# A change to a kernel

A Trainium2 kernel in raw Bass. Each change is traced through the code before it is run; then its result is given, and at the end why.

## The inputs

From the reference program:

~~~python
kernel_name = 'mk_recurrent_d2_jaxref_r8_d492d1'
~~~

The reference program's inputs, by name, type and shape:

~~~text
L0_attn_x: float32 [16, 256, 128]
L0_attn_A: float32 [64, 64]
L0_attn_Bw: float32 [64, 128]
L0_attn_Bb: float32 [64]
L0_attn_Cw: float32 [128, 64]
L0_attn_Cb: float32 [128]
L0_attn_Dw: float32 [128, 128]
L0_attn_Db: float32 [128]
L0_attn_W_ih: float32 [384, 128]
L0_attn_b_ih: float32 [384]
L0_attn_W_hh: float32 [384, 128]
L0_attn_b_hh: float32 [384]
L0_attn_proj_w: float32 [128, 128]
L0_attn_proj_b: float32 [128]
L0_attn_gate_w: float32 [2, 128]
L0_attn_gate_b: float32 [2]
L0_ffn_Wr: float32 [128, 8]
L0_ffn_W1: float32 [8, 128, 512]
L0_ffn_b1: float32 [8, 512]
L0_ffn_W2: float32 [8, 512, 128]
L0_ffn_b2: float32 [8, 128]
L1_attn_wq: float32 [1024, 128]
L1_attn_bq: float32 [1024]
L1_attn_wk: float32 [1024, 128]
L1_attn_bk: float32 [1024]
L1_attn_wv: float32 [1024, 128]
L1_attn_bv: float32 [1024]
L1_attn_wo: float32 [128, 1024]
L1_attn_bo: float32 [128]
L1_ffn_router_w: float32 [160, 128]
L1_ffn_expert_bias: float32 [160]
L1_ffn_w_gate: float32 [160, 64, 128]
L1_ffn_w_down: float32 [160, 128, 64]
L1_ffn_w_gate_shared: float32 [64, 128]
L1_ffn_w_down_shared: float32 [128, 64]
~~~

## The kernel

This version passes the check below. Parts that the changes do not touch are left out, as marked.

~~~python
from contextlib import ExitStack
import numpy as np
import concourse.bass as bass
from concourse import mybir
ALU = mybir.AluOpType
ACT = mybir.ActivationFunctionType
F32 = mybir.dt.float32
BF16 = mybir.dt.bfloat16
I32 = mybir.dt.int32
F32R = mybir.dt.float32r
U8 = mybir.dt.uint8
AX_X = mybir.AxisListType.X
P = 128
B, T = 16, 256
NTOK = B * T
NT = NTOK // P
NG = NTOK // 512
E0, F0 = 8, 512
# ... lines 19 to 24 stand in the diff
STEPS_ROUTING = 16
STEPS_RESIDENT = 0
EPS = 1e-5
HEADS, HD = 16, 64
PAIRS = HEADS // 2
E1, TOPK1, F1 = 160, 8, 64
SLOT_TILES = -(-(NTOK * TOPK1 // P + E1 // 2) // 8) * 8
# ... lines 32 to 36 left out
        self.sem, self.n = sem, 0
# ... lines 38 to 41 left out
def build(nc, x, gin_w, half_w, misc_w, cols, rows, b2, w1, b1, w2,
          attn_w, attn_cols, attn_rows, router, router_row, w_gate, w_down, shared_gate, shared_down,
          jcols, sel_w, iotas, out):
    with ExitStack() as ctx:
        def sb(name, shape, dt=F32):
            return ctx.enter_context(nc.sbuf_tensor(name, shape, dt))
        def bank(name):
            return ctx.enter_context(nc.psum_tensor(name, [P, 512], F32))
# ... lines 50 to 56 stand in the diff
        ln_sq = sb("ln_sq", [P, NT])
        ln_std = sb("ln_std", [P, NT])
        ln_rstd = sb("ln_rstd", [P, NT])
        eps_col = sb("eps_col", [P, 1])
        misc = sb("misc", [P, 612])
        ident, upper, ones = misc[:, 0:128], misc[:, 128:256], misc[:, 256:384]
        dwT, desc, rgT = misc[:, 384:512], misc[:, 512:520], misc[:, 520:530]
        slot_base = misc[:, 530:546]
        spare = misc[:, 546:610]
# ... lines 66 to 68 left out
        def sb(name, shape, dt=F32, stack=layer0):
            return stack.enter_context(nc.sbuf_tensor(name, shape, dt))
# ... lines 71 to 75 left out
        gin_bias = sb("gin_bias", [P, 4])
        gin = sb("gin", [P, 4, B, T])
# ... lines 78 to 94 stand in the diff
        th_zv = sb("th_zv", [P, 2, 16])
        cand = sb("cand", [P, 16])
# ... lines 97 to 105 left out
        x_all = x_tok[:, :, :].rearrange("p n d -> p (n d)")
        scr = second[:, :, :].rearrange("p n d -> p (n d)")
        scr2 = hist_s[:, :, :].rearrange("p b t -> p (b t)")
        layer0.close()
        def sb(name, shape, dt=F32):
            return ctx.enter_context(nc.sbuf_tensor(name, shape, dt))
# ... lines 112 to 116 left out
        w_high1 = under("w_high1", NTOK, [P, 2 * HEADS * HD], F32R)
# ... lines 118 to 123 left out
        w_high0 = under("w_high0", NTOK // 2, [P, 2 * HEADS * HD], F32R)
        att = sb("att", [P, NT, P])
        att_flat = att[:, :, :].rearrange("p n d -> p (n d)")
        w_qk_high = [w_high0[:, :], w_high1[:, :]]
        hsT = gate1[:, 0:NTOK]
# ... lines 129 to 135 stand in the diff
        place8 = sb("place8", [P, NT, TOPK1])
        slot = sb("slot", [P, NT, TOPK1], I32)
        w8 = sb("w8", [P, NT, TOPK1])
        top8 = sb("top8", [P, NT, TOPK1])
        pair_row = sb("pair_row", [1, 4 * P], U8)
# ... lines 141 to 149 stand in the diff
        rT = small[:, 0:E1]
        cnt_f, cnt_inc, cnt_even, first_odd = (small[:, E1 + E1 // 2 * k:E1 + E1 // 2 * (k + 1)] for k in range(4))
        sel_f = small[:, E1:E1 + 63]
        cnt_i = small[:, 3 * E1:3 * E1 + E1 // 2].bitcast(I32)
# ... lines 154 to 162 left out
        def sb(name, shape, dt=F32, stack=attn_stack):
            return stack.enter_context(nc.sbuf_tensor(name, shape, dt))
        xb = sb("xb", [P, 2 * P])
        xr = sb("xr", [P, 2, T], F32R)
        qT = sb("qT", [P, 2, 2, T], F32R)
        kT = sb("kT", [P, 2, 2, T], F32R)
# ... lines 169 to 177 stand in the diff
        attn_stack.close()
        def sb(name, shape, dt=F32):
            return ctx.enter_context(nc.sbuf_tensor(name, shape, dt))
        slots_x = xn_tok[:, 0:16, :].rearrange("p (u h s) d -> p u h (s d)", u=2, h=2)
# ... lines 182 to 189 left out
        ps_t = [bank("ps_t0"), bank("ps_t1")]
        ps_r, ps_n, ps_zv, ps_rows = ps_rec[0], ps_rec[1], ps_t[0], ps_t[1]
        ps_qk, ps_v, ps_s, ps_ctx, ps_o = ps_rec[0], ps_rec[1], ps_up, ps_t[0], ps_t[1]
# ... lines 193 to 213 left out
        zeroed0 = sem("zeroed0")
# ... lines 215 to 217 left out
        scattered0 = [sem("scattered0_even"), sem("scattered0_odd")]
        gathered0 = [sem("rows0_gathered_even"), sem("rows0_gathered_odd")]
        rnn_ready = sem("rnn_ready")
# ... lines 221 to 228 left out
        x0_in = sem("x0_in")
        x0_turned = sem("x0_turned")
# ... lines 231 to 236 stand in the diff
        dve_step = sem("dve_step")
        silu_th = sem("silu_th")
# ... lines 239 to 300 left out
             "down1_done", "y_out", "y_stored"))
        recip_done = sem("recip_done")
# ... lines 303 to 310 stand in the diff
        @block.sync
        def _(sp):
            xd = x.rearrange("(n p) d -> p n d", p=P)
            for c in range(4):
                sp.dma_start(x_tok[:, 8 * c:8 * c + 8, :], xd[:, 8 * c:8 * c + 8, :]).then_inc(x_loaded[c], 16)
            sp.wait_ge(cleared, 1)
            for c in range(4):
                sp.wait_ge(x_loaded[c], 16)
            sp.wait_ge(consts_loaded, 16 * 7)
# ... lines 320 to 328 stand in the diff
                    .then_inc(x0_in, 16)
# ... lines 330 to 342 stand in the diff
                sp.dma_start(dst, src).then_inc(consts_loaded, 16)
            sp.wait_ge(y_ready, NG)
            sp.wait_ge(zeroed, 16 * (SLOTS // 1024))
            for dst, src in ((aw[:, :, :], attn_w.rearrange("p (k n) -> p k n", k=4)),
                             (acols[:, :, :], attn_cols.rearrange("p (k n) -> p k n", k=2)),
                             (sg_w[:, :], shared_gate), (sd_w[:, :], shared_down),
                             (arows[:, :], attn_rows.partition_broadcast(P))):
                sp.dma_start(dst, src).then_inc(attn_loaded, 16)
            sp.wait_ge(x1_ready, NG)
# ... lines 352 to 355 left out
            sp.dma_start(par_dram.rearrange("(p c) -> p c", p=P), tile_edge[:, :]).then_inc(table_stored, 16)
# ... lines 357 to 366 left out
            def load_slots(it, h, u):
                sp.dma_start(slots_x[:, u, h, :].rearrange("p (s d) -> p s d", d=P),
                             xs_dram[bass.ds(it * 1024 + h * 512, 512), :].rearrange("(s p) d -> p s d", p=P)) \
                    .then_inc(x_in[h][u], 16)
            def store_rows(it, h):
                sp.wait_ge(y_out[h], it + 2)
                sp.dma_start(ys_dram[bass.ds(it * 1024 + h * 512, 512), :].rearrange("(s p) d -> p s d", p=P),
# ... lines 374 to 386 left out
            for h in range(2):
                sp.sem_inc(y_stored[h], 16)
# ... lines 389 to 397 left out
            for g in range(NG):
                sp.wait_ge(y1_done, g + 2)
                sp.dma_start(outd[:, 4 * g:4 * g + 4, :], x_tok[:, 4 * g:4 * g + 4, :]).then_inc(stored, 16)
            sp.wait_ge(stored, 16 * NG)
# ... lines 402 to 407 left out
        def _(pool):
            nc.gpsimd.memset(zeros[:, :], 0.0).then_inc(cleared, 1)
            def load_expert(e):
                pool.dma_start(w1_sb[:, e % 2, :], w1[e]).then_inc(w1_loaded[e % 2], 16)
                pool.dma_start(w2_sb[:, e % 2, :, :], w2[e].rearrange("(c p) d -> p c d", p=P)) \
                    .then_inc(w2_loaded[e % 2], 16)
            load_expert(0)
            load_expert(1)
            pool.wait_ge(xn_ready, 4)
            pool.wait_ge(cleared, 1)
# ... lines 418 to 424 stand in the diff
                    pool.wait_ge(rnn_ready, STEPS_ROUTING + n * 6 // 5 - 2)
                for k in range(2):
# ... lines 427 to 447 stand in the diff
                pool.wait_ge(y_used, g + 1)
# ... lines 449 to 453 left out
            nc.gpsimd.tensor_tensor(w_low[:, :], w_qk, w_qk_high[0].bitcast(F32), ALU.subtract).then_inc(w_split, 1)
            pool.wait_ge(zeroed, 16 * (SLOTS // 1024))
            for n in range(NT):
                pool.wait_ge(slots_ready, n // 8 + 1)
                for k in range(TOPK1):
# ... lines 459 to 462 left out
                    nc.gpsimd.indirect_dma_start(xs_dram, bass.IndirectOffsetOnAxis(ap=slot[:, n, k:k + 1], axis=0),
                                                 xn_tok[:, n, :], None).then_inc(scattered[k % 2], 16)
            for h in range(2):
                pool.wait_ge(y_stored[h], 16 * (NBODY + 1))
            for i in range(NT * TOPK1):
                if i >= 16:
                    pool.wait_ge(acc1_used, i - 15)
                    if i % 2 == 0:
                        pool.wait_ge(tr_done, 2 * HB * PAIRS + (i - 16) // 2)
                if i >= 3:
                    pool.wait_ge(gathered[(i - 3) % 16], 16 * ((i - 3) // 16 + 1))
                nc.gpsimd.indirect_dma_start(rows_g[:, i % 16, :], None, ys_dram,
                                             bass.IndirectOffsetOnAxis(
                                                 ap=slot[:, i // TOPK1, i % TOPK1:i % TOPK1 + 1], axis=0)) \
                    .then_inc(gathered[i % 16], 16)
        @block.scalar
        def _(act):
# ... lines 480 to 484 left out
            act.dma_start(b2_sb[:, :], b2.partition_broadcast(P)).then_inc(consts_loaded, 16)
# ... lines 486 to 493 stand in the diff
                nc.scalar.activation(ln_std[:, :], ln_sq[:, :], ACT.Sqrt, bias=eps_col[:, :], scale=1.0 / P) \
# ... lines 495 to 499 left out
            def gin_out(g):
                act.wait_ge(turned, g + 1)
                nc.scalar.copy(xnT[:, 512 * g:512 * g + 512], ps_t[g % 2][:, :]).then_inc(xnT_ready, 1)
# ... lines 503 to 509 left out
            for c in range(4):
                square(0, scr2, c)
                if c == 0:
                    nc.scalar.activation(ln_rstd[:, NT - 1:NT], eps_col[:, :], ACT.Sqrt)
# ... lines 514 to 517 left out
            for g in (NG - 2, NG - 1):
# ... lines 519 to 530 left out
            def rows_out(g):
                act.wait_ge(x0_turned, g + 1)
                nc.scalar.copy(slots0_xT[:, :], ps_rows[:, 0:256]).then_inc(x0T_ready, 1)
            def unit(e, g):
                for j, chunks in enumerate(((0,), (1, 2), (3,), ())):
                    step(STEPS_BEFORE + g * 4 + j)
                    for c in chunks:
                        act.wait_ge(up_ready, g * 4 + c + 1)
                        if c >= 2:
                            act.wait_ge(down_done, g * 4 + c - 1)
                        nc.scalar.activation(h_sb[:, c % 2, :], ps_up[c % 2][:, 0:256], ACT.Gelu,
                                             bias=b1_sb[:, bass.ds(e * 4 + c, 1)]).then_inc(gelu_ready, 1)
                rows_out(g + 1)
            act.wait_ge(consts_loaded, 16 * 7)
            nc.scalar.activation(h_sb[:, 0, 0:16], ident[:, 0:16], ACT.Gelu)
            with act.Fori(0, STEPS_BEFORE // 4) as u:
# ... lines 547 to 549 left out
            with act.Fori(0, E0) as e:
                with act.Fori(0, UNITS0) as i:
                    unit(e, e * UNITS0 + i)
            with act.Fori((STEPS_BEFORE + STEPS_MOE) // 4, T // 4) as u:
                for j in range(4):
                    step(u * 4 + j)
            for g in range(NG):
# ... lines 557 to 561 left out
                if g < 4:
                    act.wait_ge(acc_final, 8 * g + 8)
                    nc.scalar.activation(sil[:, 1024 * g:1024 * g + 1024],
                                         xn_tok[:, 8 * g:8 * g + 8, :].rearrange("p n d -> p (n d)"), ACT.Tanh,
# ... lines 566 to 573 left out
            for g in range(NG):
                act.wait_ge(turned, NG + g + 1)
                nc.scalar.copy(xnT[:, 512 * g:512 * g + 512], ps_t[g % 2][:, :]).then_inc(xnT_ready, 1)
# ... lines 577 to 580 left out
            nc.scalar.mul(acols[:, 0, :], acols[:, 0, :], HD ** -0.5).then_inc(wq_scaled, 1)
# ... lines 582 to 586 left out
            def copy_inputs(b, x):
                nc.scalar.activation(xb[:, :], xnT[:, bass.ds((b % B) * T, T)], ACT.Identity).then_inc(xb_ready, 1)
            def inputs_high(b, x):
                nc.scalar.activation(xr[:, 0, :], xnT[:, bass.ds((b % B) * T, T)], ACT.Identity).then_inc(xr_high, 1)
            def qk_out(p, j, x, waits):
# ... lines 592 to 594 left out
                nc.scalar.activation(qT[:, j % 2, 0, :], ps_qk[:, 0:T], ACT.Identity, bias=acols[:, 0, j:j + 1])
                nc.scalar.activation(kT[:, j % 2, 0, :], ps_qk[:, T:2 * T], ACT.Identity, bias=acols[:, 1, j:j + 1]) \
# ... lines 597 to 603 left out
            def gate_y1(m):
                act.wait_ge(acc1_used, m * 32)
                act.wait_ge(y1_done, m)
                nc.scalar.activation(th_y.rearrange("p (n d) -> p n d", d=P), xn_tok[:, bass.ds(m * 4 - 4, 4), :],
# ... lines 608 to 613 left out
            def exps(p, j, a, waits):
# ... lines 615 to 617 left out
                for i in range(2):
                    nc.scalar.activation(probs[:, a, i, :], ps_s[a][:, T * i:T * i + T], ACT.Exp,
                                         bias=negmax[:, a, i:i + 1],
                                         accum_out=sums[:, j % 4, i, a:a + 1]).then_inc(exp_done, 1)
            def attend(b, x, first):
                for j in range(PAIRS):
                    p = b * PAIRS + j
                    early = first and j == 0
                    qk_out(p + 1, (j + 1) % PAIRS, x, not early)
                    if j == PAIRS - 2:
                        inputs_high(b + 1, x)
                    if j == PAIRS - 1:
# ... lines 630 to 641 left out
            def attend_half(b0, x):
# ... lines 643 to 646 left out
                if x:
                    act.wait_ge(q_mm, b0 * PAIRS + 1 + 2 * x)
# ... lines 649 to 651 left out
                qk_out(b0 * PAIRS, 0, x, False)
# ... lines 653 to 655 left out
                rsums_out((b0 + HB) * PAIRS - 1, True)
                probs_out((b0 + HB) * PAIRS - 1, 1, True)
# ... lines 658 to 661 left out
            act.sem_inc(y_out[0], 1)
# ... lines 663 to 665 left out
            def rows0_out(it):
                act.wait_ge(down1_done[0], it + 1)
                act.wait_ge(y_stored[0], 16 * (it + 1))
                nc.scalar.copy(slots_y[:, 0, :], ps_t[0][:, :]).then_inc(y_out[0], 1)
# ... lines 670 to 681 left out
            for g in range(NG):
# ... lines 683 to 686 left out
            gate_y1(NG)
        @block.tensor
        def _(pe):
            pe.wait_ge(consts_loaded, 16 * 7)
            def turn(g, layer=0):
                pe.wait_ge(xn_ready, 4 * layer + g // 2 + 1)
# ... lines 693 to 699 stand in the diff
                if g + 1 < NG:
                    turn(g + 1)
                pe.wait_ge(xnT_ready, g + 1)
                for k, dst in enumerate((ps_up[0][:, :], ps_up[1][:, :], ps_y[:, 0, :], ps_y[:, 1, :])):
                    if g:
                        pe.wait_ge(gin_act if k < 2 else gin_dve, 2 * (g - 1) + k % 2 + 1)
                    nc.tensor.matmul(dst, ginw[:, 128 * k:128 * k + 128], xnT[:, 512 * g:512 * g + 512],
# ... lines 707 to 711 left out
            last.then_inc(logits_ready, 1)
            def rank_sums(k):
# ... lines 714 to 720 stand in the diff
            def input_r(t):
                nc.tensor.matmul(ps_r[:, 0:16], ident, gin[:, 0, :, t], start=True, stop=False, skip_group_check=True)
            def input_zv(t):
                nc.tensor.matmul(ps_zv[:, 0:32], ident, gin[:, 1:3, :, t], start=True, stop=False,
                                 skip_group_check=True)
            def step(t, early=None, late=None):
                pe.wait_ge(rnn_ready, t + 1)
# ... lines 728 to 746 left out
            def turn_rows(g):
                pe.wait_ge(x0_in, 16 * (g + 1))
# ... lines 749 to 755 stand in the diff
                    pe.wait_ge(x0T_ready, g + 1)
                    pe.wait_ge(w1_loaded[wbuf], 16 * (ep + 1))
# ... lines 758 to 761 left out
            def down(g, ep, wbuf, j):
                pe.wait_ge(gelu_ready, g * 4 + j + 1)
                if j == 0:
                    pe.wait_ge(w2_loaded[wbuf], 16 * (ep + 1))
                    pe.wait_ge(y0_out, g + 1)
# ... lines 767 to 770 left out
                last.then_inc(down_done, 1)
            def unit(g, ep, wbuf):
# ... lines 773 to 775 left out
                t = STEPS_BEFORE + g * 4
# ... lines 777 to 781 left out
            pe.wait_ge(gin_act, 2 * NG)
            pe.wait_ge(gin_dve, 2 * NG)
            pe.wait_ge(rnn_ready, 1)
# ... lines 785 to 795 left out
            with pe.Fori(STEPS_ROUTING // 4, STEPS_BEFORE // 4) as u:
# ... lines 797 to 799 left out
            with pe.Fori(0, E0 // 2) as ep:
                for half in range(2):
                    with pe.Fori(0, UNITS0) as i:
                        unit((ep * 2 + half) * UNITS0 + i, ep, half)
            with pe.Fori((STEPS_BEFORE + STEPS_MOE) // 4, T // 4) as u:
                for j in range(4):
                    step(u * 4 + j)
            pe.wait_ge(rnn_ready, T + 1)
            pe.wait_ge(ssm_ready, T + 1)
            pe.wait_ge(x0T_ready, UNITS0 * E0 + 1)
            for g in range(NG):
# ... lines 811 to 813 left out
                for n in range(4 * g, 4 * g + 4):
                    b, h = n // 2, n % 2
                    ssm, rnn = (bank[:, 128 * (n % 4):128 * (n % 4) + 128] for bank in (ps_up[g % 2], ps_t[g % 2]))
# ... lines 817 to 821 left out
            for g in range(NG):
# ... lines 823 to 825 left out
            for n in range(NT):
                pe.wait_ge(xnT_ready, NG + n // 4 + 1)
# ... lines 828 to 843 left out
            for n in range(NT):
                dst = (ps_rec[n % 2])[:, 0:E1]
                if n >= 2:
                    pe.wait_ge(place_read, n - 1)
                nc.tensor.matmul(dst, tiles_ahead[:, n:n + 1].to_broadcast([65, P]), tile_tot, start=True, stop=False)
                nc.tensor.matmul(dst, upper_b, chosen[:, n, :], start=False, stop=True).then_inc(place_mm, 1)
            pe.wait_ge(place_read, NT)
            def three_passes(dst, left, right):
                for k, (a_, b_) in enumerate(((0, 0), (0, 1), (1, 0))):
                    last = nc.tensor.matmul(dst, left[a_], right[b_], start=(k == 0), stop=(k == 2))
# ... lines 854 to 874 left out
            def both_scores(j):
                for i in range(2):
                    for k, (a_, b_) in enumerate(((0, 0), (0, 1), (1, 0))):
# ... lines 878 to 884 left out
            def turn_probs(h, p, a, waits):
# ... lines 886 to 888 left out
                for kc in range(2):
                    for i in range(2):
                        last = nc.tensor.transpose(ps_y[:, a, T * kc + P * i:T * kc + P * i + P],
                                                   probs[:, a, i, P * kc:P * kc + P], ident)
                last.then_inc(tr_done, 1)
            def turn_rsums(p, last_v):
                pe.wait_ge(recip_done, p + 1)
                pe.wait_ge(v_ready, last_v)
                for i in range(2):
                    last = nc.tensor.transpose(ps_v[:, T + P * i:T + P * i + P],
                                               rsums[:, i, :, :].rearrange("p a d -> p (a d)"), ident)
# ... lines 900 to 921 left out
            def attend(b, x, first):
                for j in range(PAIRS):
# ... lines 924 to 932 left out
                    if not (first and j < 2):
                        project(p - 2, (j - 2) % PAIRS, None if first else b)
                    if not early:
                        pe.wait_ge(rsumsT_ready, p)
                    v_mm_(b + (j + 1) // PAIRS, (j + 1) % PAIRS, p + 1, x)
                    if not early:
                        values(p - 1, (j - 1) % PAIRS, x, not (first and j == 1))
                    turn_probs(p * 2, p, 0, not early)
                    qk_mm(b + (j + 2) // PAIRS, (j + 2) % PAIRS, p + 2, x)
            words = pair_row[:, :].bitcast(I32)
            def turn_slots(i, u, h):
                pe.wait_ge(x_in[h][u % 2], 16 * (i + u // 2 + 1))
                for s in range(4):
                    last = nc.tensor.transpose(ps_rec[h][:, P * s:P * s + P], slots_x[:, u % 2, h, P * s:P * s + P], ident)
# ... lines 947 to 949 left out
            def load_word(it, h):
                pe.reg_mov(last_word[h], next_word[h])
                pe.reg_load(next_word[h], words[0:1, bass.ds(it * 2 + h, 1)])
# ... lines 953 to 957 left out
            def up1(it, h):
                pairs = pairs_of(next_word[h])
                pe.wait_ge(xT_ready[h], it + 1)
                for s in range(4):
                    last = nc.tensor.matmul(ps_up[h][:, P * s:P * s + P], slots_xT[:, h, P * s:P * s + P],
                                            gate1[:, bass.ds(pairs[s] * P, P)], start=True, stop=True)
                last.then_inc(up1_done[h], 1)
            def turn_hidden(it, h):
                pe.wait_ge(silu1_done[h], it + 1)
                for s in range(4):
                    last = nc.tensor.transpose(ps_y[:, h, P * s:P * s + P], hid[:, h, P * s:P * s + P], ident)
                last.then_inc(h_turned[h], 1)
            def down_1(it, h, reg):
# ... lines 971 to 973 left out
                for s in range(4):
                    last = nc.tensor.matmul(ps_t[h][:, P * s:P * s + P], hidT[:, h, P * s:P * s + P],
                                            down1[:, :, :].rearrange("p k n -> p (k n)")[:, bass.ds(pairs[s] * P, P)],
# ... lines 977 to 994 left out
            def attend_half(b0, x):
                pe.wait_ge(w_split, x + 1)
                qk_mm(b0, 0, b0 * PAIRS, x)
                v_mm_(b0, 0, b0 * PAIRS, x)
                qk_mm(b0, 1, b0 * PAIRS + 1, x)
# ... lines 1000 to 1002 left out
                p = (b0 + HB) * PAIRS
                turn_rsums(p - 1, p + 1 + x)
                turn_probs(2 * p - 1, p - 1, 1, True)
                project(p - 2, PAIRS - 2, None)
# ... lines 1007 to 1009 left out
                values(p - 1, PAIRS - 1, x, True)
# ... lines 1011 to 1016 left out
                project(p - 1, PAIRS - 1, None)
            attend_half(0, 0)
            pe.wait_ge(v_ready, HB * PAIRS + 1)
            pe.wait_ge(rsumsT_ready, HB * PAIRS)
# ... lines 1021 to 1031 left out
            def shared_down_mm(g):
# ... lines 1033 to 1035 left out
                for s in range(4):
                    n = 4 * g + s
                    last = nc.tensor.matmul(ps_t[g % 2][:, P * s:P * s + P], hsT[0:F1, P * n:P * n + P], sd_w[:, :],
# ... lines 1039 to 1042 left out
            for g in range(NG):
# ... lines 1044 to 1049 left out
            shared_down_mm(NG - 1)
            pe.wait_ge(shared_ready, NG)
# ... lines 1052 to 1055 left out
            pe.wait_ge(y1_filled, NG)
            attend_half(HB, 1)
        @block.vector
        def _(dve):
            steps = Count(dve_done)
            def chain(ins):
                dve.wait_ge(dve_done, steps.raised_by(ins))
            def across(col, shape):
                return col.unsqueeze(len(shape) - 1).to_broadcast(shape)
            V = nc.vector
            chain(V.memset(eps_col[:, :], EPS))
            def centre(layer, c):
# ... lines 1068 to 1074 stand in the diff
                dve.wait_ge(squared, 4 + c + 1)
                red = V.tensor_reduce(ln_sq[:, s],
# ... lines 1077 to 1080 left out
            def scale_rows(layer):
                dve.wait_ge(std_ready, 4 + layer)
                chain(V.reciprocal(ln_rstd[:, :], ln_std[:, :]))
                for c in range(4):
                    s = slice(8 * c, 8 * c + 8)
                    V.tensor_tensor(xn_tok[:, s, :], xn_tok[:, s, :], across(ln_rstd[:, s], [P, 8, P]), ALU.mult) \
# ... lines 1087 to 1091 left out
                                AX_X, ALU.add).then_inc(var_ready, 1)
            def scale0(c):
# ... lines 1094 to 1100 stand in the diff
                chain(V.tensor_scalar(halfw[:, 0:768], halfw[:, 0:768], 0.5, None, ALU.mult))
                chain(V.tensor_tensor(gin_bias[:, 0:2], cols_sb[:, 0:2], cols_sb[:, 3:5], ALU.add))
# ... lines 1103 to 1126 left out
            for g in (NG - 2, NG - 1):
# ... lines 1128 to 1138 left out
            V.tensor_tensor(lg, psl[:, :, 0:8], across(col[0], wide), ALU.subtract).then_inc(routed0, 1)
            V.memset(hist_s[0:64, :, 0], 0.0).then_inc(ssm_ready, 1)
            V.memset(hist_g[:, :, 0], 0.0).then_inc(rnn_ready, 1)
            dve.sem_inc(y0_out, 1)
            def step(t):
# ... lines 1144 to 1160 left out
                V.scalar_tensor_tensor(out=hist_g[:, :, t + 1], in0=zg[:, :], scalar=0.5, in1=newn[:, :],
                                       op0=ALU.mult, op1=ALU.add).then_inc(rnn_ready, 1)
                dve.wait_ge(rnn_ready, t + 2)
# ... lines 1164 to 1167 left out
            def scale_probs():
                chain(V.reciprocal(col[1], col[0]))
                chain(V.tensor_tensor(lg, lg, across(col[1], wide), ALU.mult))
            def find_best(k):
                chain(V.tensor_reduce(col[2 + k], lg, AX_X, ALU.max))
                chain(V.tensor_tensor(eq, lg, across(col[2 + k], wide), ALU.is_equal))
# ... lines 1174 to 1176 left out
            def mark_best(k):
                ohk = oh[:, :, 8 * k:8 * k + 8]
                chain(V.tensor_tensor(ohk, eq, across(col[4], wide), ALU.is_equal))
# ... lines 1180 to 1189 left out
            kept, slot_f, lost = (scr[:, 2048 + 64 * k:2112 + 64 * k] for k in range(3))
# ... lines 1191 to 1194 left out
            def add_ranks():
                chain(V.tensor_tensor(a, a, ps_up[0][:, :], ALU.subtract))
                dve.wait_ge(ranks_ready, 2)
                chain(V.tensor_tensor(a, a, ps_up[1][:, :], ALU.add))
            def keep_ranks():
                chain(V.scalar_tensor_tensor(out=b_, in0=a, scalar=float(CAP0), in1=scr[:, 1024:1536],
# ... lines 1201 to 1205 left out
            def sum_experts(part, src):
                chain(V.tensor_reduce(part.rearrange("p (n k) -> p k n", k=2),
# ... lines 1208 to 1215 stand in the diff
            def weigh_kept():
                for k in range(2):
# ... lines 1218 to 1248 left out
            sum_experts(slot_f, a)
# ... lines 1250 to 1252 left out
            weigh_kept()
            def unit(e, g):
# ... lines 1255 to 1261 stand in the diff
            with dve.Fori(STEPS_ROUTING // 4, STEPS_BEFORE // 4) as u:
                for j in range(4):
                    step(u * 4 + j)
# ... lines 1265 to 1273 stand in the diff
                                       in1=xn_tok[:, n, :], op0=ALU.mult, op1=ALU.add).then_inc(acc_final, 1)
            with dve.Fori((STEPS_BEFORE + STEPS_MOE) // 4, (T - NT) // 4) as u:
                for j in range(4):
                    step(u * 4 + j)
# ... lines 1278 to 1284 stand in the diff
                    at = (n // 2, slice(128 * (n % 2), 128 * (n % 2) + 128))
                    last = V.scalar_tensor_tensor(out=gin[:, 2, at[0], at[1]],
                                                  in0=ps_t[g % 2][:, 128 * (n % 4):128 * (n % 4) + 128],
# ... lines 1288 to 1290 left out
                if g % 2 == 0:
                    q = slice(512 * g, 512 * g + 1024)
                    dve.wait_ge(silu_th, g // 2 + 1)
                    V.scalar_tensor_tensor(out=sil[:, q], in0=sil[:, q], scalar=1.0,
                                           in1=xn_tok[:, :, :].rearrange("p n d -> p (n d)")[:, q],
# ... lines 1296 to 1308 left out
            for k in range(3):
                chain(V.tensor_copy(part_b, rrow))
                last = V.tensor_copy(bias_b[32 * k:32 * k + 1, :], part_b)
                if k < 2:
                    chain(V.tensor_tensor(rrow, rrow, part_b, ALU.subtract))
# ... lines 1314 to 1320 left out
            dve.wait_ge(sil_ready, NG // 2)
            dve.wait_ge(x1_ready, NG)
# ... lines 1323 to 1345 left out
            chain(V.tensor_scalar(cnt_i, cnt_f, float(P - 1), None, ALU.add))
# ... lines 1347 to 1352 left out
            chain(V.tensor_tensor(cnt_f, cnt_inc, cnt_f, ALU.subtract))
            chain(V.tensor_scalar(offs2[:, :, 0], cnt_f, float(P), None, ALU.mult))
# ... lines 1355 to 1358 left out
            V.tensor_tensor(tile_tot[64:65, :], offs[64:65, :], bias_b[64:65, :], ALU.subtract).then_inc(offs_ready, 1)
# ... lines 1360 to 1377 left out
            def tile_table():
                dve.wait_ge(weights_done, 4 * TOPK1)
                for c in range(4):
                    chain(V.tensor_scalar(junk[:, c % 2, 0:E1 // 2], cnt_inc, jcol[:, c:c + 1], None, ALU.is_le))
                    last = V.tensor_reduce(tile_e[:, c:c + 1], junk[:, c % 2, 0:E1 // 2], AX_X, ALU.add)
                chain(last)
                chain(V.tensor_scalar(tile_e[:, :], tile_e[:, :], float(E1 // 2 - 1), None, ALU.min))
                V.tensor_copy(tile_u8[:, :], tile_e[:, :]).then_inc(table_ready, 1)
                for c in range(4):
                    last = V.scalar_tensor_tensor(out=junk[:, c % 2, 0:E1 // 2], in0=pair_iota, scalar=tile_e[:, c:c + 1],
                                                  in1=first_odd, op0=ALU.is_equal, op1=ALU.mult,
                                                  accum_out=tile_edge[:, c:c + 1])
                    chain(last)
                V.scalar_tensor_tensor(out=tile_edge[:, :], in0=jcol[:, :], scalar=-float(P), in1=tile_edge[:, :],
# ... lines 1392 to 1398 left out
            def add_row(m, t4, k):
                n = m * 4 + t4
                dve.wait_ge(gathered[(t4 % 2) * 8 + k], 16 * (m * 2 + t4 // 2 + 1))
                row = rows_g[:, (t4 % 2) * 8 + k, :]
                if k:
                    dve.wait_ge(acc1_used, m * 32 + t4 * 8 + k)
                V.scalar_tensor_tensor(out=xn_tok[:, n, :], in0=row, scalar=w8[:, n, k:k + 1],
                                       in1=xn_tok[:, n, :], op0=ALU.mult, op1=ALU.add).then_inc(acc1_used, 1)
            def output_part(m, k):
                q = bass.ds(m * 4 - 4, 4)
                th = th_y.rearrange("p (n d) -> p n d", d=P)
                if k == 0:
                    dve.wait_ge(y1_silu, m)
                    V.scalar_tensor_tensor(out=th, in0=th, scalar=1.0, in1=xn_tok[:, q, :],
# ... lines 1413 to 1416 left out
                else:
                    dve.wait_ge(y1_part, m * 2)
                    V.scalar_tensor_tensor(out=x_tok[:, q, :], in0=th, scalar=0.5, in1=x_tok[:, q, :],
                                           op0=ALU.mult, op1=ALU.add).then_inc(y1_done, 1)
            def inputs_low(b, x):
                dve.wait_ge(xr_high, b + 1 + x)
                V.tensor_tensor(xr[:, 1, :], xnT[:, bass.ds((b % B) * T, T)], xr[:, 0, :].bitcast(F32), ALU.subtract) \
                    .then_inc(xr_ready, 1)
            def qk_low(p, j, x):
                dve.wait_ge(qk_high, p + 1 + x)
                for k, dst in enumerate((qT, kT)):
# ... lines 1428 to 1438 left out
            def invert_sums(p, j):
                dve.wait_ge(exp_done, p * 4 + 4)
                V.reciprocal(inverse[:, :], sums[:, j % 4, :, :].rearrange("p i a -> p (i a)")).then_inc(inverse_done, 1)
                dve.wait_ge(inverse_done, p + 1)
                V.tensor_copy(rsums[:, :, :, :].rearrange("p i a d -> p (i a) d"),
                              inverse[:, :].unsqueeze(2).to_broadcast([P, 4, HD])).then_inc(recip_done, 1)
# ... lines 1445 to 1448 left out
            def output_out(b):
                dve.wait_ge(out_done, b * PAIRS + PAIRS)
# ... lines 1451 to 1504 left out
            dve.sem_inc(y_out[1], 1)
# ... lines 1506 to 1516 left out
            def rows1_out(it):
                dve.wait_ge(down1_done[1], it + 1)
                dve.wait_ge(y_stored[1], 16 * (it + 1))
                V.tensor_copy(slots_y[:, 1, :], ps_t[1][:, :]).then_inc(y_out[1], 1)
# ... lines 1521 to 1543 left out
            dve.wait_ge(y1_filled, NG)
            dve.sem_inc(y1_done, 1)
# ... lines 1546 to 1549 left out
def kernel(**inputs):
    import concourse.bacc as _bacc
    from concourse.bass_utils import run_bass_kernel_spmd as _run
    I = {k: np.asarray(v) for k, v in inputs.items()}
# ... lines 1554 to 1567 left out
    spare = np.array([[SLOTS0 + k * NTOK + n * P + p for n in range(NT) for k in range(2)] for p in range(P)], f)
# ... lines 1569 to 1601 left out
~~~

## The check

Each version is built for the chip and then run in the instruction-level simulator with its race detector on. The run must end, and the outputs must be finite and agree with the reference within bounds. A version can fail by a data race, a semaphore race, a deadlock, NaN or inf, wrong values, a read of memory that it has not written, or a refusal by the build. The simulator fills memory that was never written with NaN and refuses most reads of bytes that still belong to an earlier tile.

## Change 1, to the kernel above

~~~diff
--- before.py
+++ after.py
@@ -19,6 +19,7 @@
 FC = F0 // P
 CAP0 = int(NTOK * 1.25 / E0)
 SLOTS0 = 2 * CAP0 * E0
+W0 = P + 2
 UNITS0 = 2 * CAP0 // 256
 STEPS_MOE = UNITS0 * E0 * 4
 STEPS_BEFORE = 56
@@ -50,7 +51,10 @@
         def sem(name):
             return ctx.enter_context(nc.semaphore(name))
         x_tok = sb("x_tok", [P, NT, P])
-        xn_tok = sb("xn_tok", [P, NT, P])
+        xn_buf = sb("xn_buf", [P, NT * W0])
+        xn_tok = xn_buf[:, 0:NT * P].rearrange("p (n d) -> p n d", d=P)
+        xn_wide = xn_buf[:, :].rearrange("p (n d) -> p n d", d=W0)
+        xn0, xn0_ids = xn_wide[:, :, 0:P], xn_wide[:, :, P:W0].bitcast(I32)
         xnT = sb("xnT", [P, NTOK])
         ln_sum = sb("ln_sum", [P, NT])
         ln_mean = sb("ln_mean", [P, NT])
@@ -78,17 +82,17 @@
         hist_g = sb("hist_g", [P, B, T + 1])
         hist_s = sb("hist_s", [P, B, T + 1])
         b2_sb = sb("b2_sb", [P, E0 * P])
-        zeros = sb("zeros", [P, 1024])
+        zeros = sb("zeros", [P, 8 * W0])
         w1_sb = sb("w1_sb", [P, 2, F0])
         w2_sb = sb("w2_sb", [P, 2, FC, P])
         b1_sb = sb("b1_sb", [P, E0 * FC])
         h_sb = sb("h_sb", [P, 2, 256])
-        slots0_x = sb("slots0_x", [P, 2, P])
+        slots0_x = sb("slots0_x", [P, 2, W0])
         slots0_xT = sb("slots0_xT", [P, 256])
         slots0_y = sb("slots0_y", [P, 2, P])
         second = sb("second", [P, NT, P])
         slot_to = sb("slot_to", [P, NT, 2], I32)
-        slot_from = sb("slot_from", [P, NT, 2], I32)
+        row_ids = sb("row_ids", [P, 2, 2], I32)
         w0 = sb("w0", [P, NT, 2])
         gate = sb("gate", [P, NT, 2])
         th_r = sb("th_r", [P, 16])
@@ -129,7 +133,7 @@
         th_y = gate1[:, 0:512]
         w_low = under("w_low", 0, [P, 2 * HEADS * HD], F32R)
         aw = sb("aw", [P, 4, HEADS * HD])
-        acols = sb("acols", [P, 2, PAIRS])
+        acols = xn_buf[:, NT * P + 0:NT * P + 16].rearrange("p (k n) -> p k n", k=2)
         arows = sb("arows", [P, HEADS * HD + P])
         sg_w = sb("sg_w", [P, F1])
         sd_w = sb("sd_w", [F1, P])
@@ -141,9 +145,9 @@
         edge = sb("edge", [P, SLOT_TILES])
         iota = sb("iota", [P, P + E1 // 2])
         slot_iota, pair_iota = iota[:, 0:P], iota[:, P:P + E1 // 2]
-        jcol = sb("jcol", [P, 4])
-        tile_e = sb("tile_e", [P, 4])
-        tile_edge = sb("tile_edge", [P, 4])
+        jcol = xn_buf[:, NT * P + 16:NT * P + 20]
+        tile_e = xn_buf[:, NT * P + 20:NT * P + 24]
+        tile_edge = xn_buf[:, NT * P + 24:NT * P + 28]
         tile_u8 = sb("tile_u8", [P, 4], U8)
         rows_g = sb("rows_g", [P, 16, P])
         small = rows_g[:, :, :].rearrange("p n d -> p (n d)")
@@ -169,9 +173,9 @@
         v_sb = sb("v_sb", [P, 2, 2, P])
         probs = sb("probs", [P, 2, 2, T])
         probsT = sb("probsT", [P, 2, 2, T])
-        negmax = sb("negmax", [P, 2, 2])
-        sums = sb("sums", [P, 4, 2, 2])
-        inverse = sb("inverse", [P, 4])
+        negmax = xn_buf[:, NT * P + 28:NT * P + 32].rearrange("p (a i) -> p a i", a=2)
+        sums = xn_buf[:, NT * P + 32:NT * P + 48].rearrange("p (j i a) -> p j i a", j=4, i=2)
+        inverse = xn_buf[:, NT * P + 48:NT * P + 52]
         rsums = top8[:, :, :].rearrange("p n k -> p (n k)").rearrange("p (i a d) -> p i a d", i=2, a=2)
         rsumsT = sb("rsumsT", [P, T])
         ctxT = sb("ctxT", [P, 2 * P])
@@ -231,6 +235,8 @@
         x0T_ready = sem("x0T_ready")
         y0_out = sem("y0_out")
         y0_stored = sem("y0_stored")
+        ids_kept = sem("row_ids_kept")
+        rows_cleared = sem("rows_cleared")
         up_ready = sem("up_ready")
         gelu_ready = sem("gelu_ready")
         down_done = sem("down_done")
@@ -303,8 +309,8 @@
         inverse_done = sem("inverse_done")
         xs_dram = nc.dram_tensor("xs_dram", (SLOTS, P), F32, kind="Internal").ap()
         ys_dram = nc.dram_tensor("ys_dram", (SLOTS, P), F32, kind="Internal").ap()
-        xs0_dram = nc.dram_tensor("xs0_dram", (SLOTS0 + 2 * NTOK, P), F32, kind="Internal").ap()
-        ys0_dram = nc.dram_tensor("ys0_dram", (SLOTS0 + P, P), F32, kind="Internal").ap()
+        xs0_dram = nc.dram_tensor("xs0_dram", (SLOTS0 + 2 * NTOK, W0), F32, kind="Internal").ap()
+        ys0_dram = nc.dram_tensor("ys0_dram", (1 + 2 * NTOK, P), F32, kind="Internal").ap()
         pair_dram = nc.dram_tensor("pair_dram", (4 * P,), U8, kind="Internal").ap()
         par_dram = nc.dram_tensor("par_dram", (4 * P,), F32, kind="Internal").ap()
         block = ctx.enter_context(nc.Block())
@@ -320,9 +326,11 @@
             with sp.Fori(0, SLOTS0 // 1024) as i:
                 sp.dma_start(xs0_dram[bass.ds(i * 1024, 1024), :].rearrange("(p r) d -> p (r d)", p=P), zeros[:, :]) \
                     .then_inc(zeroed0, 16)
-            sp.dma_start(ys0_dram[SLOTS0:, :], zeros[:, 0:P]).then_inc(zeroed0, 16)
+            for i in range(2 * NTOK // 1024):
+                sp.dma_start(ys0_dram[1 + i * 1024:1025 + i * 1024, :].rearrange("(p r) d -> p (r d)", p=P),
+                             zeros[:, 0:1024]).then_inc(rows_cleared, 16)
             with sp.Fori(0, SLOTS // 1024) as i:
-                sp.dma_start(xs_dram[bass.ds(i * 1024, 1024), :].rearrange("(p r) d -> p (r d)", p=P), zeros[:, :]) \
+                sp.dma_start(xs_dram[bass.ds(i * 1024, 1024), :].rearrange("(p r) d -> p (r d)", p=P), zeros[:, 0:1024]) \
                     .then_inc(zeroed, 16)
             def load_unit(g):
                 sp.dma_start(slots0_x[:, :, :], xs0_dram[bass.ds(g * 256, 256), :].rearrange("(s p) d -> p s d", p=P)) \
@@ -330,13 +338,16 @@
             for k in range(2):
                 sp.wait_ge(scattered0[k], 16 * NT)
             load_unit(0)
-            sp.sem_inc(y0_stored, 16)
             with sp.Fori(0, UNITS0 * E0) as g:
                 sp.wait_ge(x0_turned, g + 1)
+                sp.wait_ge(ids_kept, g + 1)
                 load_unit((g + 1) % (UNITS0 * E0))
-                sp.wait_ge(y0_out, g + 2)
-                sp.dma_start(ys0_dram[bass.ds(g * 256, 256), :].rearrange("(s p) d -> p s d", p=P),
-                             slots0_y[:, :, :]).then_inc(y0_stored, 16)
+            sp.wait_ge(y0_stored, 32 * UNITS0 * E0)
+            for g in range(NG):
+                for k, dst in enumerate((xn_tok, second)):
+                    row = 1 + k * NTOK + 512 * g
+                    sp.dma_start(dst[:, 4 * g:4 * g + 4, :],
+                                 ys0_dram[row:row + 512, :].rearrange("(n p) d -> p n d", p=P)).then_inc(gathered0[k], 16)
             sp.wait_ge(x0_in, 16 * (UNITS0 * E0 + 1))
             sp.wait_ge(acc_final, NT)
             for dst, src in ((rT, router), (rrow, router_row), (jcol[:, :], jcols), (sel_f, sel_w), (iota[:, :], iotas)):
@@ -418,7 +429,7 @@
             nc.gpsimd.memset(hist_s[64:128, :, :], 2.0).then_inc(cleared, 1)
             pool.wait_ge(cleared, 2)
             pool.wait_ge(routed0, 3)
-            pool.wait_ge(zeroed0, 16 * (SLOTS0 // 1024 + 1))
+            pool.wait_ge(zeroed0, 16 * (SLOTS0 // 1024))
             pool.wait_ge(rnn_ready, STEPS_RESIDENT + 1)
             for n in range(NT):
                 if n >= 4:
@@ -427,21 +438,24 @@
                     if n:
                         pool.wait_ge(scattered0[k], 16 * n)
                     nc.gpsimd.indirect_dma_start(xs0_dram, bass.IndirectOffsetOnAxis(ap=slot_to[:, n, k:k + 1], axis=0),
-                                                 xn_tok[:, n, :], None).then_inc(scattered0[k], 16)
-            for e in range(2, E0):
-                pool.wait_ge(down_done, 4 * UNITS0 * (e - 1))
-                load_expert(e)
-            for k in range(2):
-                pool.wait_ge(scattered0[k], 16 * NT)
-            pool.wait_ge(y0_stored, 16 * (UNITS0 * E0 + 1))
-            pool.wait_ge(rnn_ready, STEPS_BEFORE + STEPS_MOE + STEPS_RESIDENT + 1)
-            for n in range(NT):
-                for k, dst in enumerate((xn_tok, second)):
-                    if n:
-                        pool.wait_ge(gathered0[k], 16 * n)
-                    nc.gpsimd.indirect_dma_start(dst[:, n, :], None, ys0_dram,
-                                                 bass.IndirectOffsetOnAxis(ap=slot_from[:, n, k:k + 1], axis=0)) \
-                        .then_inc(gathered0[k], 16)
+                                                 xn_wide[:, n, :], None).then_inc(scattered0[k], 16)
+            def keep_ids(g):
+                pool.wait_ge(x0_in, 16 * (g + 1))
+                nc.gpsimd.tensor_copy(row_ids[:, :, :], slots0_x[:, :, P:W0].bitcast(I32)).then_inc(ids_kept, 1)
+            pool.wait_ge(rows_cleared, 16 * (2 * NTOK // 1024))
+            for g in range(UNITS0 * E0):
+                if g:
+                    pool.wait_ge(y0_stored, 32 * g)
+                keep_ids(g)
+                pool.wait_ge(y0_out, g + 2)
+                pool.wait_ge(ids_kept, g + 1)
+                for c in range(2):
+                    k = (g % UNITS0 * 2 + c) // (CAP0 // P)
+                    nc.gpsimd.indirect_dma_start(ys0_dram, bass.IndirectOffsetOnAxis(ap=row_ids[:, c, k:k + 1], axis=0),
+                                                 slots0_y[:, c, :], None).then_inc(y0_stored, 16)
+                if (g + 1) % UNITS0 == 0 and (g + 1) // UNITS0 + 1 < E0:
+                    pool.wait_ge(down_done, 4 * (g + 1))
+                    load_expert((g + 1) // UNITS0 + 1)
             for g in range(NG):
                 tok = slice(512 * g, 512 * g + 512)
                 pool.wait_ge(sil_ready, g // 2 + 1)
@@ -486,8 +500,8 @@
             act.dma_start(b1_sb[:, :], b1).then_inc(consts_loaded, 16)
             def square(layer, scratch, c):
                 act.wait_ge(centred, 4 * layer + c + 1)
-                nc.scalar.activation(scratch[:, 1024 * c:1024 * c + 1024],
-                                     xn_tok[:, 8 * c:8 * c + 8, :].rearrange("p n d -> p (n d)"),
+                nc.scalar.activation(scratch[:, 1024 * c:1024 * c + 1024].rearrange("p (n d) -> p n d", d=P),
+                                     (xn0, xn_tok)[layer][:, 8 * c:8 * c + 8, :],
                                      ACT.Square).then_inc(squared, 1)
             def deviation(layer):
                 act.wait_ge(var_ready, 4 + layer)
@@ -693,7 +707,7 @@
                 if g >= 2:
                     pe.wait_ge(xnT_ready, NG * layer + g - 1)
                 for s in range(4):
-                    last = nc.tensor.transpose(ps_t[g % 2][:, 128 * s:128 * s + 128], xn_tok[:, 4 * g + s, :], ident)
+                    last = nc.tensor.transpose(ps_t[g % 2][:, 128 * s:128 * s + 128], (xn0, xn_tok)[layer][:, 4 * g + s, :], ident)
                 last.then_inc(turned, 1)
             turn(0)
             for g in range(NG):
@@ -714,7 +728,7 @@
                 pe.wait_ge(routed0, 2)
                 nc.tensor.matmul(ps_up[k][:, :], (ones, upper)[k], scr[:, 1024:1536], start=True, stop=True) \
                     .then_inc(ranks_ready, 1)
-            warm_b = zeros[:, :].bitcast(BF16)
+            warm_b = zeros[:, 0:1024].bitcast(BF16)
             def keep_warm(n):
                 for _ in range(n):
                     nc.tensor.matmul(ps_y[:, 1, :], warm_b[:, 0:P], warm_b[:, 0:512], start=True, stop=True)
@@ -749,7 +763,7 @@
                 if not isinstance(g, int):
                     pe.wait_ge(x0T_ready, g)
                 for s in range(2):
-                    last = nc.tensor.transpose(ps_rows[:, P * s:P * s + P], slots0_x[:, s, :], ident)
+                    last = nc.tensor.transpose(ps_rows[:, P * s:P * s + P], slots0_x[:, s, 0:P], ident)
                 last.then_inc(x0_turned, 1)
             def up(g, ep, wbuf, j):
                 if j == 0:
@@ -1068,7 +1082,7 @@
                 s = slice(8 * c, 8 * c + 8)
                 chain(V.tensor_reduce(ln_sum[:, s], x_tok[:, s, :], AX_X, ALU.add))
                 chain(V.tensor_scalar(ln_mean[:, s], ln_sum[:, s], 1.0 / P, None, ALU.mult))
-                V.tensor_tensor(xn_tok[:, s, :], x_tok[:, s, :], across(ln_mean[:, s], [P, 8, P]), ALU.subtract) \
+                V.tensor_tensor((xn0, xn_tok)[layer][:, s, :], x_tok[:, s, :], across(ln_mean[:, s], [P, 8, P]), ALU.subtract) \
                     .then_inc(centred, 1)
             def variance(c):
                 s = slice(8 * c, 8 * c + 8)
@@ -1094,7 +1108,7 @@
                 cols_c = slice(8 * c, 8 * c + 8)
                 dve.wait_ge(std_ready, c + 1)
                 chain(V.reciprocal(ln_rstd[:, cols_c], ln_std[:, cols_c]))
-                V.tensor_tensor(xn_tok[:, cols_c, :], xn_tok[:, cols_c, :], across(ln_rstd[:, cols_c], [P, 8, P]),
+                V.tensor_tensor(xn0[:, cols_c, :], xn0[:, cols_c, :], across(ln_rstd[:, cols_c], [P, 8, P]),
                                 ALU.mult).then_inc(xn_ready, 1)
             def gin_biases():
                 dve.wait_ge(consts_loaded, 16 * 7)
@@ -1208,8 +1222,7 @@
                                       src.rearrange("p (k e n) -> p k n e", k=2, e=8), AX_X, ALU.add))
             def place_slots():
                 chain(V.tensor_scalar(lost, kept, -1.0, 1.0, ALU.mult, ALU.add))
-                chain(V.scalar_tensor_tensor(out=slot_from[:, :, :].rearrange("p n k -> p (n k)"), in0=lost,
-                                             scalar=float(SLOTS0), in1=slot_f, op0=ALU.mult, op1=ALU.add))
+                chain(V.tensor_scalar(xn0_ids, spare.rearrange("p (n k) -> p n k", k=2), float(1 - SLOTS0), None, ALU.add))
                 chain(V.tensor_tensor(lost, lost, spare, ALU.mult))
                 V.tensor_tensor(slot_to[:, :, :].rearrange("p n k -> p (n k)"), lost, slot_f, ALU.add) \
                     .then_inc(routed0, 1)
@@ -1255,7 +1268,7 @@
                 for j in range(4):
                     step(STEPS_BEFORE + g * 4 + j)
                 dve.wait_ge(down_done, g * 4 + 4)
-                dve.wait_ge(y0_stored, 16 * (g + 1))
+                dve.wait_ge(ids_kept, g + 1)
                 V.tensor_tensor(slots0_y[:, :, :], ps_y[:, 0, 0:256].rearrange("p (s d) -> p s d", d=P),
                                 b2_sb[:, bass.ds(e * P, P)].unsqueeze(1).to_broadcast([P, 2, P]), ALU.add) \
                     .then_inc(y0_out, 1)
@@ -1265,9 +1278,9 @@
             with dve.Fori(0, E0) as e:
                 with dve.Fori(0, UNITS0) as i:
                     unit(e, e * UNITS0 + i)
-            def sum_rows(n):
+            def sum_rows(n, group):
                 for k in range(2):
-                    dve.wait_ge(gathered0[k], 16 * (n + 1))
+                    dve.wait_ge(gathered0[k], 16 * (group + 1))
                 V.tensor_scalar(xn_tok[:, n, :], xn_tok[:, n, :], w0[:, n, 0:1], None, ALU.mult).then_inc(row_scaled, 1)
                 dve.wait_ge(row_scaled, n + 1)
                 V.scalar_tensor_tensor(out=xn_tok[:, n, :], in0=second[:, n, :], scalar=w0[:, n, 1:2],
@@ -1278,7 +1291,7 @@
             with dve.Fori((T - NT) // 4, T // 4) as u:
                 for j in range(4):
                     step(u * 4 + j)
-                    sum_rows((u - (T - NT) // 4) * 4 + j)
+                    sum_rows((u - (T - NT) // 4) * 4 + j, u - (T - NT) // 4)
             for g in range(NG):
                 for n in range(4 * g, 4 * g + 4):
                     dve.wait_ge(y_scaled, n + 1)
~~~

### Trace

1. The hunks in order:
- W0 = 130 is added.
- `xn_tok` becomes a packed view of `xn_buf`. `xn_wide`, `xn0` and `xn0_ids` are views with row pitch 130.
- `zeros` and `slots0_x` grow. `slot_from` goes and `row_ids` arrives.
- `acols`, `jcol`, `tile_e`, `tile_edge`, `negmax`, `sums` and `inverse` move into the tail of `xn_buf`.
- Semaphores `ids_kept` and `rows_cleared` are new. `xs0_dram` has 130 columns, `ys0_dram` has 8193 rows.
- SP clears `ys0_dram` rows 1 to 8192, no longer stores y0, and reads rows back with 16 plain DMAs on `gathered0`.
- Pool scatters wide rows, copies ids and scatters y0 rows. The indirect gathers go.
- ACT, PE and DVE use `xn0` for layer 0. `warm_b` and `turn_rows` are sliced.
- `place_slots` writes ids. The unit waits on `ids_kept`. `sum_rows` waits per group of four.

2. Sizes. CAP0 = 640, SLOTS0 = 10240, UNITS0 = 5, so there are 40 units. `xn_buf` has 4160 columns. The tail names use columns 4096 to 4147, inside it and disjoint: 0-16, 16-20, 20-24, 24-28, 28-32, 32-48, 48-52. The zero DMA moves 8*130 = 1040 elements per partition and matches `zeros`. `ys0_dram` clears are 8 DMAs of 1024 rows, the last covering 7169 to 8192.

3. Space. `xn_buf` adds 256 bytes, layer 0 adds 64+16+16 and drops 256. Later phases drop 64+48 and, in attention, 96. Growth is small and the total cannot be formed. Address shifts against overlays depend on left-out allocations, so nothing is claimed from them.

4. Ids. `spare` holds SLOTS0 + k*4096 + n*128 + p. Adding 1-10240 gives 1 + k*4096 + n*128 + p, from 1 to 8192, exact in fp32 and written as int32. The operation is a `chain`, so it is finished before the later `routed0` increment, and Pool waits `routed0` at 3. Both operands are in SBUF. Are columns 128-129 of each wide row written before the scatter? Yes, by this operation for all n and k. Empty slots carry id 0 from `zeros`, since Pool waits `zeroed0` at 160.

5. Column choice. An expert has ten 128-slot tiles, and k = (g%5*2+c)//5. Unit 2 has tiles 4 and 5, hence k = 0 and then 1. This matches 640 slots per k. Lost tokens keep the zero rows cleared earlier, and Pool waits `rows_cleared` at 128.

6. Can row ids be overwritten early? `keep_ids(g)` follows `y0_stored` at 32*g, the full total of units 0..g-1. At g=1 both scatters of unit 0 have landed; at g=39 the value is 1248. The scatter of g waits `ids_kept` at g+1, which covers the Q7 copy. Closed.

7. `slots0_x` and `slots0_y`. SP loads g+1 only after `x0_turned` g+1 and `ids_kept` g+1, so PE and Pool have both read unit g. DVE writes `slots0_y` for g after `ids_kept` g+1, an increment that follows Pool's wait for scatter g-1. `y0_out` starts with one increment, so unit g gives g+2, Pool's target. PE's `down` waits `y0_out` g+1, unchanged.

8. Deadlock on trips 0 and 39? At 0, `x0_in` 16 comes from `load_unit(0)`, the ids are copied, DVE passes and Pool scatters. At 39, `load_unit(0)` is repeated and `x0_in` reaches 656. The expert load after g=4 waits `down_done` 20 and loads expert 2; after g=29 it loads expert 7. Expert 1 was loaded at the start, so PE has work while the load runs. No cycle appears.

9. Two scatters of a unit are in flight together. Their real ids are unique, but unused slots in both tiles name row 0. In unit 4 the tiles are 8 and 9, and both have empty slots whenever fewer than 512 tokens took that expert at k=1. Nothing orders these two writes of row 0. Row 0 is never read back (rows start at 1), so values do not suffer. Whether an unordered indirect write of equal rows is reported is not settled: the passing scatters for k=0 and k=1 overlap in time but name different rows. This remains a possible data race.

10. The read-back. SP waits `y0_stored` at 1280, all scatters, so `ys0_dram` is complete, and the layer-0 scatters that read `xn_wide` are complete because SP waited `scattered0` at 512. Row 1 + k*4096 + 512*g with "(n p) d" matches token tiles 4g..4g+3. Shapes fit.

11. How do readers know group g landed? SP issues, for g = 0..7, `.then_inc(gathered0[k], 16)` with no wait between groups. So eight DMAs per k share a semaphore. DVE does `dve.wait_ge(gathered0[k], 16 * (group + 1))`. Trip 0 waits 16, trip 3 (u-56=3) waits 64, the last waits 128. Only 128 is the full total.

12. Does queue order make 16 mean group 0? The Trainium skill's DMA page says the count is made of per-engine increments, completion is not FIFO per issuing engine, and with DMAs sharing one semaphore an intermediate wait can pass on a later DMA's increments. With 128 partitions each DMA uses 16 engines. Fifteen increments from group 0 and one from group 1 give 16 while part of group 0 has not landed. DVE would then multiply `xn_tok[:, n, :]` in place.

13. Is it closed by something older? The removed Pool loop had `if n: pool.wait_ge(gathered0[k], 16 * n)` before each next gather, so each threshold had one possible source. That wait went with the block. The eight DVE steps between 216 and 224 are time, not order; in them `rnn_ready` does not depend on SP's read-back. No printed line orders group 1's increments after group 0's completion. The finding stands.

14. Remaining places. `square` writes a 3-D view of the same 1024 columns. `turn_rows` takes 0:P of 130. `warm_b` is 2048 bf16 as before. The tail is reused only after `acc_final` 32 for `jcol` and after `y_ready` for `acols`, both later than the last wide read.

15. Ranking. The intermediate waits on `gathered0` are met by differing increments on every schedule the detector considers. The resulting data race on `xn_tok` and `second` follows from them. The row-0 overlap is earlier in the run but depends on routing and on how indirect writes are judged. The forecast is a semaphore race at the first `sum_rows` wait.

Verdict before the run: it fails with a semaphore race (chance of passing: 23 in 100).

### Result

The version failed with a data race.

~~~text
RaceCondition: Single-core race (core 0)
WRITE(ys0_dram) without proper synchronization with prior op WRITE(ys0_dram) that updates y0_stored to 784, but this WRITE only waited on y0_stored >= 768. Both are SDMA packets (numbered per (queue, engine) ring, over the whole run, in the order their producers registered them): prior is packets on SWDGE queue 0 (qPoolDynamic) engines 8,9,10,11,12,13,14,15 (#124 on engine 0); current is packets on SWDGE queue 0 (qPoolDynamic) engines 0,1,2,3,4,5,6,7,8,9,10,11,12,13,14,15 (#125 on engine 0): the two DMAs spray these bytes over their engines differently (or the simulator does not know which eng [cut]
Prior Instruction I-887 :  PL DMACopy out=[dt.float32@ys0_dram_set:[[128, 8193], [1, 128]]] in=[dt.float32@slots0_y_set:[[256, 128], [1, 128]], dt.int32@row_ids_set+1:[[4, 128], [1, 1]], R[Pool_last_index_885]] queue=qPoolDynamic mode=Copy oob_is_err=True cce_op=AluOpType.bypass single_packet=False ant_dge_precooked=False  update:S[y0_stored]+=16
Current Instruction I-890 :  PL DMACopy out=[dt.float32@ys0_dram_set:[[128, 8193], [1, 128]]] in=[dt.float32@slots0_y_set+128:[[256, 128], [1, 128]], dt.int32@row_ids_set+3:[[4, 128], [1, 1]], R[Pool_last_index_888]] queue=qPoolDynamic mode=Copy oob_is_err=True cce_op=AluOpType.bypass single_packet=False ant_dge_precooked=False  update:S[y0_stored]+=16
~~~

## Trying a fix

Step 9 found this: I-887 and I-890 are the c=0 and c=1 scatters at g = 24, where 32 * 24 = 768 and 784 marks c=0. The second needs its own wait. The patch also supplies the wait between groups on `gathered0` that steps 11 to 13 miss.

~~~diff
--- before.py
+++ after.py
@@ -347,4 +347,6 @@
                 for k, dst in enumerate((xn_tok, second)):
                     row = 1 + k * NTOK + 512 * g
+                    if g:
+                        sp.wait_ge(gathered0[k], 16 * g)
                     sp.dma_start(dst[:, 4 * g:4 * g + 4, :],
                                  ys0_dram[row:row + 512, :].rearrange("(n p) d -> p n d", p=P)).then_inc(gathered0[k], 16)
@@ -452,4 +454,6 @@
                 for c in range(2):
                     k = (g % UNITS0 * 2 + c) // (CAP0 // P)
+                    if c:
+                        pool.wait_ge(y0_stored, 32 * g + 16)
                     nc.gpsimd.indirect_dma_start(ys0_dram, bass.IndirectOffsetOnAxis(ap=row_ids[:, c, k:k + 1], axis=0),
                                                  slots0_y[:, c, :], None).then_inc(y0_stored, 16)
~~~

Each scatter now starts after every earlier one has landed, so writes of row 0 are ordered; totals stay 32 per unit. Each read-back for one k starts after its predecessor's full count, so every `gathered0` threshold has one source. Neither wait depends on later work, so no cycle appears. Repeated row 0 within one scatter, the moved tail of `xn_buf` and overlays in left-out lines remain the risks, moderate against two closed faults. Chance of passing: 77 in 100.

The patched version passed the check.

The run confirms that the patched version passes the simulator's check; it was not run on a chip. The patch cures the reported race by ordering the two scatters of a unit. It gives up their overlap and that of successive read-backs for one `k`. No run tested the `gathered0` hunk alone. Repeated id 0 inside one scatter remains; a separate unused row for each empty slot would mend that.

## Why change 1 failed

The deciding rule is the one on the Trainium skill's DMA page: a wait for a DMA's full completion count orders its writes before those of another, and sharing a queue does not. Before the change, contiguous stores of 256 separate rows per unit left nothing to overlap. Row 0 is never read back, so the printed code shows no wrong value on a chip from this overlap.

The trace in hindsight. Step 9 found the pair, then left it open with "Whether an unordered indirect write of equal rows is reported is not settled", and step 15 ranked it below `gathered0` as depending "on routing". Eight experts share 4096 second choices, an average of 512. Unless every count is exactly 512, some expert falls below it, and its tiles 8 and 9 both send id 0. With the missing wait, that made the race nearly certain, and it comes before the read-back, which needs `y0_stored` at 1280.

The fault of steps 11 to 13 stands by the DMA page: with two DMAs in flight on one semaphore, an intermediate wait can pass early, and harm is possible on a chip. No run showed its failure, and the forecast named a place that comes after the reported race. In the patched version `sp.wait_ge(gathered0[k], 16 * g)` separates the groups.

To carry over. When contiguous stores become indirect scatters with a shared dump row for unused slots, treat that row as a real overlap between scatters in flight, even if it is never read. Count slots against the average load to see whether two scatters must both name it, and look for a completion wait between them.
